# A change to a kernel

A Trainium2 kernel in raw Bass. Each change is traced through the code before it is run; then its result is given, and at the end why.

## The inputs

The reference program's inputs, by name, type and shape:

~~~text
x: float32 [16, 56, 128]
ctx_1024: float32 [16, 1500, 128]
mask_BxS2_bk0: bool [16, 1500]
mask_BxS_bk0: bool [16, 56]
g_xattn: float32 [2]
g_ffn: float32 [2]
L0_xattn_Wq: float32 [128, 1024]
L0_xattn_Wkv: float32 [128, 2048]
L0_xattn_Wout: float32 [1024, 128]
L0_xattn_bout: float32 [128]
L0_ffn_input_ids: int32 [2, 64]
L0_ffn_gate_w: float32 [16, 128]
L0_ffn_gate_b: float32 [16]
L0_ffn_w13: float32 [16, 128, 128]
L0_ffn_w2: float32 [16, 128, 64]
L0_ffn_w13_s: float32 [128, 128]
L0_ffn_w2_s: float32 [128, 64]
L1_xattn_Wq: float32 [128, 128]
L1_xattn_Wk: float32 [128, 128]
L1_xattn_Wv: float32 [128, 128]
L1_xattn_gru_wih: float32 [384, 128]
L1_xattn_gru_whh: float32 [384, 128]
L1_xattn_gru_bih: float32 [384]
L1_xattn_gru_bhh: float32 [384]
L1_xattn_slot_norm_w: float32 [128]
L1_xattn_input_norm_w: float32 [128]
L1_ffn_gate_w: float32 [128, 32]
L1_ffn_gate_b: float32 [32]
L1_ffn_w1: float32 [32, 128, 512]
L1_ffn_b1: float32 [32, 512]
L1_ffn_w2: float32 [32, 512, 128]
L1_ffn_b2: float32 [32, 128]
~~~

## The kernel

This version passes the check below. Parts that the changes do not touch are left out, as marked.

~~~python
from contextlib import ExitStack
import concourse.bass as bass
from concourse import mybir
F32 = mybir.dt.float32
BF16 = mybir.dt.bfloat16
I32 = mybir.dt.int32
U32 = mybir.dt.uint32
U8 = mybir.dt.uint8
ALU = mybir.AluOpType
ACT = mybir.ActivationFunctionType
AX = mybir.AxisListType
B, S, D, M = 16, 56, 128, 1500
T = B * S
HALF = T // 2
NT = T // 128
H, DH = 16, 64
QT = 128 // H
TILES = S // QT
BT = B * TILES
KB, KN = 4, M // 4
KP, KC = 125, 3
ITEMS = BT * KB
BIG = 1e30
NOTHING = BT
UNUSED = BT + 1
# ... lines 26 to 31 stand in the diff
QB = GB // 2
QS = QB * S
ITERS = 3
HB = 2 * QB
CH = CC // 2
PHASES = 2 * ITERS
KW = 129
WIDE = 96
E1, F1, TOP1, CAP = 32, 512, 2, 68
# ... lines 41 to 46 stand in the diff
    with ExitStack() as ctx:
        def sb(name, shape, dt=F32):
            return ctx.enter_context(nc.sbuf_tensor(name, shape, dt))
        def sem(name):
            return ctx.enter_context(nc.semaphore(name))
        mean_w = sb("mean_w", [128, 128])
        ones = sb("ones", [128, 128])
        ones_b = sb("ones_b", [128, 128], BF16)
        ident = sb("ident", [128, 128])
        before = sb("before", [128, 128])
# ... lines 57 to 61 left out
        gates_in = sb("gates_in", [128, 4])
        gates = sb("gates", [128, 4])
        bout = sb("bout", [128, 1])
        xT = sb("xT", [128, T])
        xln = sb("xln", [128, T])
# ... lines 67 to 70 left out
        MO = folded[:, H * 128:].rearrange("p (h j) -> p h j", h=H)
# ... lines 72 to 74 left out
        sumsq = sb("sumsq", [CP, B, CC])
# ... lines 76 to 84 left out
        rowsum = sb("rowsum", [BT, 1])
# ... lines 86 to 103 left out
        gw0 = sb("gw0", [128, E0])
        gb0 = sb("gb0", [128, E0])
        ws = sb("ws", [128, 2 * F0])
        w2s = sb("w2s", [F0, 128])
# ... lines 108 to 110 left out
        msk = sb("msk", [128, NT, E0])
        den = sb("den", [128, NT])
# ... lines 113 to 115 left out
        wq1 = sb("wq1", [128, 128])
        wk1 = sb("wk1", [128, 128])
        wv1 = sb("wv1", [128, 128])
        wih = sb("wih", [128, 3 * D])
        whh = sb("whh", [128, 3 * D])
        G1 = sb("G1", [128, 128])
        F1w = sb("F1w", [128, 3 * D])
        bih = sb("bih", [128, 3])
        bhh = sb("bhh", [128, 3])
        hb = sb("hb", [128, 3])
        wslot = sb("wslot", [128, 1])
        wkey = sb("wkey", [128, 1])
        wkey_s = sb("wkey_s", [128, 1])
# ... lines 129 to 133 left out
        gw1 = sb("gw1", [128, E1])
        gb1 = sb("gb1", [128, E1])
        b1T = sb("b1T", [128, E1, FC])
        b2T = sb("b2T", [128, E1])
# ... lines 138 to 151 left out
        early = early_w[:, :, :].rearrange("p e c -> p (e c)")
        def carve(n, where="region"):
            tile = {"region": region, "work": work, "early": early}[where]
            used[where] += n
            assert used[where] <= tile.shape[1]
            return tile[:, used[where] - n:used[where]]
        tilesT = carve(H * (T + 2 * QT)).rearrange("p (h s) -> p h s", h=H)
        wqT, wkT, wvT, wo = (carve(H // 2 * 128).rearrange("p (h i) -> p h i", i=128) for _ in range(4))
        msq2 = carve(2 * CC * 128)
        msq = [msq2[:, k * CC * 128:(k + 1) * CC * 128] for k in range(2)]
        zero = msq2[:, 0:SLOTS]
        padd6 = carve(CC // 2 * 128)
        padd = [carve(CC // 4 * 128, "work") for _ in range(2)]
# ... lines 165 to 167 left out
        mctx = [carve(CC * 128, "early") for _ in range(KEY_BUFS)]
# ... lines 169 to 171 left out
        key_sel = carve(B * B, "early")[:CP, :].rearrange("p (b j) -> p b j", b=B)
# ... lines 173 to 179 left out
        PT = carve(KC * 128, "work").rearrange("p (c r) -> p c r", c=KC)
        acc = carve(128, "work")
        On = carve(128, "work")
        ictx = [carve(KC * 128, w).rearrange("p (c d) -> p c d", c=KC) for w in ("region", "work")]
        ictxT = [carve(KN, "work") for _ in range(2)]
# ... lines 185 to 192 stand in the diff
        keysT = region[:, GB * CC * KW:GB * CC * KW + GB * M].rearrange("p (s m) -> p s m", s=GB)
        used["work"] = 0
        A = [carve(CC * S, "work").rearrange("p (c s) -> p c s", c=CC) for _ in range(2)]
# ... lines 196 to 201 left out
        xtok = folded[:, 0:T].rearrange("p (n d) -> p n d", n=NT)
        rtok = folded[:, T:2 * T].rearrange("p (n d) -> p n d", n=NT)
        ysr = folded[:, 2 * T:2 * T + SLOTS].rearrange("p (n d) -> p n d", n=ST)
# ... lines 205 to 208 left out
        ysT = carve(SLOTS, "work")
# ... lines 210 to 213 left out
        ps = ctx.enter_context(nc.psum_tensor("ps", [128, 8, 512], F32))
        ld_x = sem("ld_x")
        ld_attn = sem("ld_attn")
        ld_small = sem("ld_small")
        ld_mask = sem("ld_mask")
        ld_mctx = [sem(f"ld_mctx{k}") for k in range(KEY_BUFS)]
        ld_itemT = [sem(f"ld_itemT{k}") for k in range(2)]
        ld_item = [sem(f"ld_item{k}") for k in range(2)]
        ld_ffn0 = sem("ld_ffn0")
# ... lines 223 to 225 left out
        st_zero = sem("st_zero")
        st_xe = sem("st_xe")
        ld_xe = sem("ld_xe")
        st_ys = sem("st_ys")
# ... lines 230 to 245 left out
        key_sq = sem("key_sq")
        key_ss = sem("key_ss")
        key_add = sem("key_add")
        key_add3 = sem("key_add3")
        key_sum = sem("key_sum")
# ... lines 251 to 256 left out
        qa_mm = sem("qa_mm")
        qa_ev = sem("qa_ev")
        plan = sem("plan")
        plan_rs = sem("plan_rs")
        plan_rank = sem("plan_rank")
# ... lines 262 to 281 left out
        pair_ok = sem("pair_ok")
# ... lines 283 to 286 left out
        sc0_ok = sem("sc0_ok")
        rt0 = sem("rt0")
        comb_ok = sem("comb_ok")
# ... lines 290 to 295 stand in the diff
        e0_y = sem("e0_y")
        res1 = sem("res1")
        g1_mm = sem("g1_mm")
        g1_ev = sem("g1_ev")
        hb_ok = sem("hb_ok")
# ... lines 301 to 346 left out
        ye_ok = sem("ye_ok")
        yt_mm = sem("yt_mm")
        yt_ev = sem("yt_ev")
        out_s = sem("out_s")
        xe_dram = t["xe_scratch"]
        ys_dram = t["ys_scratch"]
        block = ctx.enter_context(nc.Block())
        def half(h):
            return slice(h * HALF, (h + 1) * HALF)
        def bcast(ap, n):
            return ap.unsqueeze(len(ap.shape)).to_broadcast([*ap.shape, n])
        def over_tiles(ap):
            return ap.unsqueeze(1).to_broadcast([ap.shape[0], NT, ap.shape[1]])
        def phases(eng, phase):
            for g in range(GROUPS):
                phase(g, 0, g * PHASES)
                with eng.Fori(0, ITERS - 1) as it:
                    for w in (1, 2):
                        phase(g, w, eng.snap(it * 2 + (g * PHASES + w)))
# ... lines 366 to 371 stand in the diff
            return w < PHASES - 1 or g + 1 < GROUPS
        @block.sync
        def _(sp):
            sp.dma_start(xT[:, :], t["xT"]).then_inc(ld_x, 16)
            for r in range(TILES):
                sp.dma_start(km8[r * B:(r + 1) * B, 0:M], t["kv_mask"]).then_inc(ld_mask, 16)
            sp.dma_start(qm8[:, :], t["q_mask"]).then_inc(ld_mask, 16)
            for dst, name in ((wqT, "wqT"), (wkT, "wkT"), (wvT, "wvT"), (wo, "wo")):
                sp.dma_start(dst, t[name]).then_inc(ld_attn, 16)
            ctx_b = t["ctx"].rearrange("b (p c) d -> b p (c d)", p=CP)
            def load_batch(dst, b, done):
                for p0, p1 in ((0, 112), (112, CP)):
# ... lines 384 to 389 stand in the diff
                    sp.wait_ge(key_add, i * KEY_BUFS + (k - KEY_BUFS + 1))
                    load_batch(mctx[k], i * KEY_BUFS + k, ld_mctx[k])
            sp.wait_ge(items_ok, 1)
            n = sp.value_load(item_n[0:1, 0:1], min_val=1, max_val=ITEMS)
            def load_item(j, k, values=True):
                blk = sp.value_load(item_blk[0:1, bass.ds(j, 1)], min_val=0, max_val=B * KB - 1)
                sp.wait_ge(s_mm, j + 1)
                sp.dma_start(ictxT[k], t["ctxT_blk"][bass.ds(blk, 1), :, :].rearrange("a p c -> (a p) c")).then_inc(ld_itemT[k], 16)
                sp.dma_start(mask_row[k][0:1, 0:KN], t["kv_blk"][bass.ds(blk, 1), :]).then_inc(ld_itemT[k], 16)
                if not values:
                    return
                sp.wait_ge(o_mm, j + 1)
                sp.dma_start(ictx[k][:KP, :, :], t["ctx_blk"][bass.ds(blk, 1), :, :].rearrange("a (p c) d -> (a p) c d", c=KC)).then_inc(ld_item[k], 16)
# ... lines 403 to 406 left out
            sp.wait_ge(y_mm, 2)
            for g in range(GROUPS):
                for s in range(GB):
                    if g:
                        sp.wait_ge(u_mm, (g * PHASES - 2) * QB + s + 1)
                    for p0, p1 in ((0, 112), (112, CP)):
                        sp.dma_start(keys[p0:p1, s, :, 0:128],
                                     ctx_b[g * GB + s, p0:p1, :].rearrange("p (c d) -> p c d", c=CC)).then_inc(ld_keys[s], 16)
                    sp.dma_start(keysT[:, s, :], t["ctxT"][g * GB + s]).then_inc(ld_keys[s], 16)
            sp.wait_ge(u_mm, GROUPS * PHASES * QB)
            for e in range(0, E1 - EARLY, 4):
                sp.dma_start(late_w[:, e:e + 4, :], t["w12"][:, EARLY + e:EARLY + e + 4, :]).then_inc(ld_late[e // 4], 16)
# ... lines 419 to 426 stand in the diff
        @block.gpsimd
        def _(gp):
            gp.memset(mean_w[:, :], 1.0 / D).then_inc(const, 1)
            gp.memset(ones[:, :], 1.0).then_inc(const, 1)
# ... lines 431 to 433 left out
            gp.memset(key_sel[:, :, :], 0.0).then_inc(const, 1)
            gp.memset(ident[:, :], 0.0).then_inc(const, 1)
            gp.wait_ge(const, 7)
            gp.affine_select(out=ident[:, :], in_=ident[:, :], compare_op=ALU.not_equal, fill=1.0, base=0,
                             pattern=[[-1, 128]], channel_multiplier=1).then_inc(const, 1)
            gp.affine_select(out=before[:, :], in_=ones[:, :], compare_op=ALU.is_gt, fill=0.0, base=0,
                             pattern=[[1, 128]], channel_multiplier=-1).then_inc(const, 1)
            gp.affine_select(out=bstep[:, :], in_=ones[:BT, 0:TILES - 1], compare_op=ALU.is_ge, fill=0.0,
                             base=-B, pattern=[[-B, TILES - 1]], channel_multiplier=1).then_inc(const, 1)
            gp.affine_select(out=key_sel[:, :, :], in_=key_sel[:, :, :], compare_op=ALU.not_equal, fill=1.0 / M,
                             base=0, pattern=[[1, B], [-1, B]], channel_multiplier=0).then_inc(const, 1)
# ... lines 445 to 461 left out
            gp.memset(zero, 0.0).then_inc(const, 1)
            gp.memset(tilesT[:, :, T:T + 2 * QT], 0.0).then_inc(const, 1)
            gp.wait_ge(const, CONSTS - 1)
# ... lines 465 to 480 stand in the diff
                    gp.wait_ge(key_add3, i * KEY_BUFS + (k + 1))
                    gp.tensor_tensor(padd6[:CP, :], mctx[k][:CP, 0:CC // 2 * 128], mctx[k][:CP, CC // 2 * 128:], ALU.add).then_inc(key_add, 1)
                    gp.wait_ge(key_add, i * KEY_BUFS + (k + 1))
                    gp.wait_ge(key_sum, i * KEY_BUFS + (k + 1))
                    gp.tensor_tensor(padd[k % 2][:CP, :], padd6[:CP, 0:CC // 4 * 128], padd6[:CP, CC // 4 * 128:], ALU.add).then_inc(key_add3, 1)
            gp.wait_ge(key_sq, B)
            gp.wait_ge(key_sum, B + 2)
# ... lines 488 to 499 stand in the diff
            def item_queries(j, k, loads):
                bt = gp.value_load(item_bt[0:1, bass.ds(j, 1)], min_val=0, max_val=BT)
                gp.wait_ge(ld_itemT[k], loads)
                gp.wait_ge(s_mm, j + 1)
                gp.tensor_copy(Qk[k].rearrange("p (h q) -> p h q", h=H), tilesT[:, :, bass.ds(bt * QT, QT)])
                gp.tensor_scalar(mask_b[k][0:1, 0:KN], mask_row[k][0:1, 0:KN], -1.0, BIG, ALU.add, ALU.mult).then_inc(q_tile, 1)
            item_queries(0, 0, 32)
            with gp.Fori(0, (n + 1) // 2) as i:
                item_queries(gp.snap(i * 2 + 1), 1, i * 32 + 32)
                item_queries(gp.snap(i * 2 + 2), 0, i * 32 + 64)
# ... lines 510 to 531 left out
            gp.memset(xeT[:, SLOTS:], 0.0).then_inc(wide_ok, 1)
            for k in range(2):
                gp.memset(hT[k][:, FC * CAP:], 0.0).then_inc(wide_ok, 1)
            gp.wait_ge(slot_ok, 2)
            gp.wait_ge(tok_ev, 4)
            for k in range(TOP1):
# ... lines 538 to 544 stand in the diff
                                          bass.IndirectOffsetOnAxis(ap=gidx[:, k, j:j + 1].bitcast(U32), axis=0)).then_inc(ld_yg, 16)
        @block.scalar
        def _(act):
            def ln(k):
                for h in range(2):
                    act.wait_ge(ln_cent, 2 * k + h + 1)
                    act.activation(sq[:, half(h)], cen[:, half(h)], ACT.Square).then_inc(ln_sq, 1)
                for h in range(2):
                    act.wait_ge(ln_var, 2 * k + h + 1)
# ... lines 554 to 575 stand in the diff
                act.wait_ge(m_neg, j + 1)
                act.activation(rescale[:, k:k + 1], m_before[:, k:k + 1], ACT.Exp, bias=m_minus[:, k:k + 1])
                act.activation(P, ps[:, k, 0:KN], ACT.Exp, bias=m_minus[:, k:k + 1],
                               accum_out=l_block[:, k:k + 1]).then_inc(p_exp, 1)
            def keep_result(j):
                dst = act.value_load(item_dst[0:1, bass.ds(j, 1)], min_val=0, max_val=UNUSED)
                act.wait_ge(ot_mm, j + 1)
                act.copy(tilesT[:, :, bass.ds(dst * QT, QT)], ps[:, 4, 0:128].rearrange("p (h q) -> p h q", h=H)).then_inc(ot_ev, 1)
# ... lines 584 to 586 left out
            with act.Fori(0, (n + 1) // 2) as i:
                for k in range(2):
# ... lines 589 to 591 left out
                    act.copy(PT[:KP].rearrange("p c r -> p (c r)"), ps[:KP, 2, 0:KC * 128]).then_inc(pt_ev, 1)
                    probabilities(j + 1, 1 - k)
                    keep_result(j)
            keep_result(act.snap((n + 1) // 2 * 2))
            act.wait_ge(key_ss, B + 2)
            act.activation(rms[:, :, :], sumsq[:, :, :], ACT.Sqrt, bias=eps_rms[:CP, :], scale=1.0 / D).then_inc(rk_sd, 1)
            ln(1)
            act.wait_ge(lg0_mm, 1)
            act.activation(sc0[:, :, :].rearrange("p n e -> p (n e)"), ps[:, 4, 0:NT * E0], ACT.Sigmoid).then_inc(sc0_ok, 1)
            for j in range(2 * (PAIRS + 1)):
                p = 128 if j // 2 < PAIRS else F0
                act.wait_ge(e0_mm, j + 1)
# ... lines 604 to 613 stand in the diff
                if not isinstance(u, int) or u * QB + s >= 2:
                    act.wait_ge(u_mm, u * QB + (s - 1))
                for c in range(CH):
                    q = h * CH + c
                    i = act.activation(A[a][:CP, q, :], ps[:CP, 2 + 2 * a + h, c * S:(c + 1) * S], ACT.Exp,
                                       bias=nb[:, a, q:q + 1], scale=rkey[:, b, q:q + 1], accum_out=sm[:, a, q:q + 1])
                i.then_inc(a_exp, 1)
            def gates_of(v):
                act.wait_ge(gate_mm, v + 1)
                act.activation(rt, ps[:, 0, 0:QS], ACT.Tanh, bias=hb[:, 0:1], scale=0.5).then_inc(gru_t, 1)
                act.activation(zt, ps[:, 0, QS:2 * QS], ACT.Tanh, bias=hb[:, 1:2], scale=0.5).then_inc(gru_t, 1)
# ... lines 625 to 648 left out
            for c in range(4):
                act.wait_ge(tok_mm, c + 1)
                j0, j1 = ((0, 4), (4, NT))[c % 2]
                dst = (xtok, rtok)[c // 2][:, j0:j1, :].rearrange("p n d -> p (n d)")
                act.copy(dst, ps[:, 4 + c, 0:(j1 - j0) * 128]).then_inc(tok_ev, 1)
            for c in range(5):
# ... lines 655 to 669 stand in the diff
                for h in range(2):
                    v.wait_ge(ln_mean, 2 * k + h + 1)
                    v.tensor_tensor(cen[:, half(h)], xT[:, half(h)], ps[:, h, 0:HALF], ALU.subtract).then_inc(ln_cent, 1)
                for h in range(2):
                    v.wait_ge(ln_sd, 2 * k + h + 1)
                    v.reciprocal(rstd[:, half(h)], rstd[:, half(h)]).then_inc(ln_rec, 1)
                for h in range(2):
                    v.wait_ge(ln_rec, 2 * k + h + 1)
                    v.tensor_tensor(xln[:, half(h)], cen[:, half(h)], rstd[:, half(h)], ALU.mult).then_inc(ln_out, 1)
            def chain(signal):
                count = [0]
                def step(ins, wait=True):
                    count[0] += 1
                    ins.then_inc(signal, 1)
                    if wait:
                        v.wait_ge(signal, count[0])
# ... lines 686 to 690 left out
            v.sem_inc(key_ss, 2)
            v.sem_inc(key_sum, 2)
            v.sem_inc(key_add3, 1)
            v.sem_inc(s_mm, 2)
# ... lines 695 to 700 stand in the diff
            step(v.tensor_reduce(act_q[:, :], keepq[:, :], AX.X, ALU.max))
            step(v.tensor_reduce(act_k[:, :], km8[:BT, 0:M].rearrange("p (k m) -> p k m", k=KB), AX.X, ALU.max))
            step(v.tensor_reduce(any_k[:, :], act_k[:, :], AX.X, ALU.max))
# ... lines 704 to 708 left out
            v.tensor_reduce(rowsum[:, :], active[:, :], AX.X, ALU.add).then_inc(plan_rs, 1)
# ... lines 710 to 721 left out
            for b in range(KB):
                step(v.tensor_scalar(lists_w[:, b, 0:1], btidx[:, :], -float(NOTHING), None, ALU.add), wait=False)
                step(v.tensor_scalar(lists_w[:, b, 2:3], btidx[:, :], -float(UNUSED), lastc[:, b:b + 1], ALU.add, ALU.mult))
            assert step.count[0] == PLAN_LISTS
            v.wait_ge(plan_rank, 2)
            step(v.tensor_scalar(rank[:, :], prefix[:, :], ps[:BT, 2, 0:1], None, ALU.add))
            for b in range(KB):
                v.tensor_scalar(hot_r[b][:BT, :], iota_r[:BT, :], rank[:, b:b + 1], active[:, b:b + 1],
                                ALU.is_equal, ALU.mult).then_inc(plan_hot, 1)
            v.tensor_tensor(keep_d[:BT, :].rearrange("p (b t q) -> p t b q", t=TILES, q=QT),
                            bcast(ident[:BT, 0:BT].rearrange("p (t b) -> p t b", t=TILES), QT),
# ... lines 733 to 743 stand in the diff
            step(v.tensor_scalar(item_dst[0:1, 1:ITEMS + 1], ps[0:1, 2, 8:8 + ITEMS], float(UNUSED), None, ALU.add))
            step(v.tensor_copy(item_blk[0:1, 0:ITEMS], ps[0:1, 5, 0:ITEMS]))
# ... lines 746 to 752 stand in the diff
            v.tensor_reduce(mean_rows[:, :], ps[:B, 3, 0:CC // 4 * 128].rearrange("p (c d) -> p d c", d=D), AX.X, ALU.add).then_inc(mean_ev, 1)
            def block_maximum(j, k):
                v.wait_ge(s_mm, j + 3)
                v.scalar_tensor_tensor(m_before[:, k:k + 1], m_run[:, :], not_first[:, bass.ds(j, 1)],
                                       first_neg[:, bass.ds(j, 1)], ALU.mult, ALU.add).then_inc(m_prev, 1)
                v.tensor_reduce(m_block[:, k:k + 1], ps[:, k, 0:KN], AX.X, ALU.max).then_inc(s_max, 1)
# ... lines 759 to 763 left out
            def accumulate(j, k):
# ... lines 765 to 769 left out
                v.wait_ge(o_mm, j + 3)
                v.scalar_tensor_tensor(acc, acc, rescale[:, k:k + 1], ps[:, 3, 0:128],
                                       ALU.mult, ALU.add).then_inc(acc_ok, 1)
# ... lines 773 to 778 stand in the diff
                for k in range(2):
                    j = v.snap(i * 2 + k)
                    block_maximum(j + 1, 1 - k)
                    accumulate(j, k)
            keep, base, part = cen, sq, rstd
            v.wait_ge(mean_mm, 1)
            v.tensor_copy(meanT[:, :], ps[:, 7, 0:B]).then_inc(mean_ev, 1)
            v.wait_ge(gates_ok, 1)
            step = chain(y_keep)
            step(v.tensor_tensor(gate_bout[:, :], bout[:, :], gates[:, 0:1], ALU.mult), wait=False)
# ... lines 789 to 813 left out
            step(v.tensor_tensor(msk[:, :, :], over_tiles(iota_e[:, 0:E0]), bcast(idxf[:, :, 0], E0), ALU.is_equal))
            for k in range(1, TOP0):
                step(v.tensor_tensor(hot[:, :, :], over_tiles(iota_e[:, 0:E0]), bcast(idxf[:, :, k], E0), ALU.is_equal))
                step(v.tensor_tensor(msk[:, :, :], msk[:, :, :], hot[:, :, :], ALU.add))
            step(v.tensor_tensor(msk[:, :, :], msk[:, :, :], sc0[:, :, :], ALU.mult))
# ... lines 819 to 828 stand in the diff
                if j >= 2:
                    v.wait_ge(e0_y, j - 1)
# ... lines 831 to 836 stand in the diff
                v.scalar_tensor_tensor(xT[:, half(h)], ps[:, 4 + h, 0:HALF], gates[:, 2:3], xT[:, half(h)],
# ... lines 838 to 847 stand in the diff
            def maxima(g, k, u, m):
                (s, h), a, b, n = divmod(m, 2), m // 2 % 2, g * GB + k * QB + m // 2, u * HB + m
                c = slice(h * CH, (h + 1) * CH)
                v.wait_ge(a_mm, n + 1)
                v.tensor_reduce(mx[:, a, c], ps[:CP, 2 + 2 * a + h, 0:CH * S].rearrange("p (c s) -> p c s", s=S),
                                AX.X, ALU.max).then_inc(a_max, 1)
# ... lines 854 to 1008 left out
        def _(pe):
# ... lines 1010 to 1021 left out
            for f, (left, right) in enumerate(((wqT, wkT), (wvT, wo))):
                for q in range(4):
# ... lines 1024 to 1026 left out
                    for m in range(4):
                        pair = 4 * (q // 2) + m
                        mm = pe.matmul(ps[:, 4 + q, m * 128:(m + 1) * 128], left[r0:r0 + DH, pair, :],
                                       right[r0:r0 + DH, pair, :], start=True, stop=True)
# ... lines 1031 to 1050 stand in the diff
                                            (2, 8, lambda b: lists_w[:, b, 2:3]), (6, 0, lambda b: first_w[:, b, :])):
                        rows = 128 if bank == 6 else 1
                        for blk in range(KB):
                            mm = pe.matmul(ps[:rows, bank, col:col + ITEMS], left(blk), hot_r[blk][:BT, :],
                                           start=(blk == 0), stop=(blk == KB - 1))
                    mm.then_inc(plan_list, 1)
# ... lines 1057 to 1068 left out
            with pe.Fori(0, (n + 1) // 2) as i:
                for k in range(2):
                    j = pe.snap(i * 2 + k)
                    pe.wait_ge(p_exp, j + 1)
                    for c in range(KC):
                        mm = pe.transpose(ps[:KP, 2, c * 128:(c + 1) * 128],
# ... lines 1075 to 1080 left out
                    for c in range(KC):
                        mm = pe.matmul(ps[:, 3, 0:128], PT[:KP, c, :], ictx[k][:KP, c, :], start=(c == 0), stop=(c == KC - 1))
# ... lines 1083 to 1089 left out
            for h in range(2):
                mm = pe.matmul(ps[:, h, 0:HALF], ones[:BT, :], keep_d[:BT, half(h)], start=True, stop=True)
# ... lines 1092 to 1094 left out
            pe.matmul(ps[:, 7, 0:B], MS[:, :], meanT[:, :], start=True, stop=True).then_inc(ymean_mm, 1)
            pe.wait_ge(ot_ev, last + 2)
            for h in range(2):
                for head in range(H):
                    mm = pe.matmul(ps[:, 5 + h, 0:HALF], MO[:, head, :], tilesT[:, head, half(h)],
                                   start=(head == 0), stop=(head == H - 1))
                mm.then_inc(y_mm, 1)
            ln(1)
            pe.wait_ge(ld_small, 16 * SMALL)
            pe.wait_ge(ln_out, 4)
# ... lines 1105 to 1134 stand in the diff
                    pe.wait_ge(e0_h, j + 1)
                else:
                    pe.wait_ge(e0_up, j + 1)
                w, x = (w2p[:, pair, :], hh[j % 2]) if pair < PAIRS else (w2s[:, :], hh[j % 2][:F0, :])
# ... lines 1139 to 1152 stand in the diff
                pe.wait_ge(q_ok, u + 1)
                pe.wait_ge(ld_keys[k * QB + s], (g + 1) * 48)
                if not isinstance(n, int) or n >= 4:
                    pe.wait_ge(a_exp, n - 3)
                for c in range(CH):
                    mm = pe.matmul(ps[:CP, 2 + 2 * a + h, c * S:c * S + WIDE],
                                   keysT[:, k * QB + s, :].rearrange("p (m c) -> p c m", c=CC)[:, h * CH + c, :],
                                   qT[:, k, s * S:s * S + WIDE], start=True, stop=True)
                mm.then_inc(a_mm, 1)
            def update(g, k, u, m):
# ... lines 1163 to 1168 left out
                for c in range(h * CH, (h + 1) * CH):
                    mm = pe.matmul(ps[:S, 6 + a, 0:KW], A[a][:CP, c, :], keys[:, k * QB + s, c, :],
# ... lines 1171 to 1173 left out
            def gru_start(v_, k):
# ... lines 1175 to 1181 left out
                for s in range(QB):
                    mm = pe.transpose(ps[:, 1, s * S:(s + 1) * S], UnN[:S, s, :], ident[:S, 0:S])
# ... lines 1184 to 1223 left out
            for j in range(NT):
                mm = pe.matmul(ps[:, 0, j * E1:(j + 1) * E1], xln[:, j * 128:(j + 1) * 128], gw1[:, :], start=True, stop=True)
            mm.then_inc(lg1_mm, 1)
            for c in range(4):
                src = (xln, xT)[c // 2]
                j0, j1 = ((0, 4), (4, NT))[c % 2]
                for j in range(j0, j1):
                    mm = pe.transpose(ps[:, 4 + c, (j - j0) * 128:(j - j0 + 1) * 128], src[:, j * 128:(j + 1) * 128], ident[:, :])
                mm.then_inc(tok_mm, 1)
            pe.wait_ge(rt1_hot, 1)
            for j in range(NT):
                for i in range(j + 1):
                    mm = pe.matmul(ps[:, 1, j * E1:(j + 1) * E1], before_b[:, :] if i == j else ones_b[:, :],
# ... lines 1237 to 1240 left out
            for c in range(5):
                if c >= 2:
                    pe.wait_ge(xe_ev, c - 1)
                for j in range(4 * c, min(4 * c + 4, ST)):
                    mm = pe.transpose(ps[:, 4 + c % 2, j % 4 * 128:(j % 4 + 1) * 128], xe[:, j, :], ident[:, :])
# ... lines 1246 to 1248 left out
            def hidden(e):
                if e == 0:
                    pe.wait_ge(ld_early, 16)
                    pe.wait_ge(wide_ok, 3)
                if e >= EARLY and (e - EARLY) % 4 == 0:
                    pe.wait_ge(ld_late[(e - EARLY) // 4], 16)
                pe.wait_ge(xe_ev, min(5, ((e + 1) * CAP - 1) // 512 + 1))
                if e >= 2:
                    pe.wait_ge(h_b, e - 1)
                for c in range(FC):
                    mm = pe.matmul(ps[:, e % 2, c * CAP:c * CAP + WIDE], weights(e)[:, c * 128:(c + 1) * 128],
                                   xeT[:, e * CAP:e * CAP + WIDE], start=True, stop=True)
                mm.then_inc(h_mm, 1)
            def result(e):
                g = e // 4
                if e % 4 == 0 and g >= 2:
                    pe.wait_ge(ye_ok, g - 1)
                pe.wait_ge(h_ok, e + 1)
                for c in range(FC):
# ... lines 1268 to 1273 stand in the diff
                    hidden(e + 1)
# ... lines 1275 to 1287 stand in the diff
def kernel(**inputs):
    import numpy as np
    import concourse.bacc as _bacc
# ... lines 1291 to 1293 left out
    def heads(w):
        return w.T.reshape(H // 2, 2 * DH, D).transpose(1, 0, 2)
    ctx = a["ctx_1024"]
    wkv = a["L0_xattn_Wkv"]
    w13 = a["L0_ffn_w13"]
# ... lines 1299 to 1342 left out
    tensors["ys_scratch"] = nc.dram_tensor("ys_scratch", (SLOTS, D), _mybir.dt.float32).ap()
# ... lines 1344 to 1347 left out
~~~

## The check

Each version is built for the chip and then run in the instruction-level simulator with its race detector on. The run must end, and the outputs must be finite and agree with the reference within bounds. A version can fail by a data race, a semaphore race, a deadlock, NaN or inf, wrong values, a read of memory that it has not written, or a refusal by the build. The simulator fills memory that was never written with NaN and refuses most reads of bytes that still belong to an earlier tile. The race detector takes semaphore waits and drains, with what follows from them, as order. Queue order serves between TensorE's matmuls and transposes, except in the row-tile case below; on another engine it does not order a compute instruction's write after an earlier compute instruction's read, whatever the distance. It also counts as data races, when nothing orders them, two engines on one PSUM bank and 32-partition quadrant, reads included; two matmuls from different row tiles of one tiling mode into one bank and quadrant; and two Pool instructions in which different Q7 cores both read or both write the same 16 partitions, the cores being counted from each operand's start partition. A wait on an engine's compute instruction covers its earlier compute instructions. Most reads of SBUF or PSUM bytes last written under another tensor's name are refused, padding included.

## Change 1, to the kernel above

~~~diff
--- before.py
+++ after.py
@@ -26,6 +26,7 @@
 KEY_BUFS = 4
 E0, F0, TOP0, ROUTE = 16, 64, 4, 2.5
 PAIRS = E0 // 2
+PARTS = 96
 CP, CC = 125, 12
 GB = 8
 GROUPS = B // GB
@@ -41,6 +42,7 @@
 FC = F1 // 128
 SLOTS = E1 * CAP
 ST = SLOTS // 128
+YC = (ST + 3) // 4
 TRASH = SLOTS
 EARLY = 8
 def build_program(nc, t):
@@ -185,8 +187,10 @@
         used["early"] = 0
         w13 = carve(2 * E0 * F0, "early").rearrange("p (g n) -> p g n", g=2)
         w2p = carve(PAIRS * 128, "early").rearrange("p (e d) -> p e d", e=PAIRS)
-        pair_sel = carve(PAIRS * 128, "early").rearrange("p (e d) -> p e d", e=PAIRS)
-        combT = carve(T, "early")
+        pair_sel = carve(PAIRS * 64, "early").bitcast(BF16).rearrange("p (e d) -> p e d", e=PAIRS)
+        combT = carve(T // 2, "early").bitcast(BF16)
+        parts = carve(NT * PARTS // 2, "early").bitcast(BF16).rearrange("p (n r) -> p n r", n=NT)
+        ident_b = carve(64, "early").bitcast(BF16)
         sg = [carve(HALF, "early") for _ in range(2)]
         hh = [carve(HALF, "early") for _ in range(2)]
         keys = region[:CP, 0:GB * CC * KW].rearrange("p (s c d) -> p s c d", s=GB, d=KW)
@@ -290,6 +294,7 @@
         combT_mm = sem("combT_mm")
         combT_ok = sem("combT_ok")
         e0_mm = sem("e0_mm")
+        e0_share = sem("e0_share")
         e0_act = sem("e0_act")
         e0_up = sem("e0_up")
         e0_h = sem("e0_h")
@@ -366,6 +371,8 @@
                 phase(g, PHASES - 1, g * PHASES + PHASES - 1)
         def quad(g, k):
             return slice((g * 2 + k) * QS, (g * 2 + k + 1) * QS)
+        def slot_rows_after(c):
+            return (min((c + 1) * 512, SLOTS) - 1) // (4 * CAP) * 4 + 3
         def loads_next(g, w):
             return w == 0 or (w == PHASES - 1 and g + 1 < GROUPS)
         def prepares(g, w):
@@ -384,6 +391,16 @@
                     sp.dma_start(dst[p0:p1, :], ctx_b[bass.ds(b, 1), p0:p1, :].rearrange("a p c -> (a p) c")).then_inc(done, 16)
             for k in range(KEY_BUFS):
                 load_batch(mctx[k], k, ld_mctx[k])
+            small = [(gates_in[:, 0:2], t["g_xattn"].to_broadcast([128, 2])),
+                     (gates_in[:, 2:4], t["g_ffn"].to_broadcast([128, 2])),
+                     (bout[:, :], t["bout"]), (gw0[:, :], t["gw0"]), (gb0[:, :], t["gb0"].to_broadcast([128, E0])),
+                     (ws[:, :], t["ws"]), (w2s[:, :], t["w2s"]), (wq1[:, :], t["wq1"]), (wk1[:, :], t["wk1"]),
+                     (wv1[:, :], t["wv1"]), (wih[:, :], t["wih"]), (whh[:, :], t["whh"]), (bih[:, :], t["bih"]),
+                     (bhh[:, :], t["bhh"]), (wslot[:, :], t["wslot"]), (wkey[:, :], t["wkey"]), (gw1[:, :], t["gw1"]),
+                     (gb1[:, :], t["gb1"].to_broadcast([128, E1])), (b1T[:, :, :], t["b1T"]), (b2T[:, :], t["b2T"])]
+            assert len(small) == SMALL
+            for dst, src in small:
+                sp.dma_start(dst, src).then_inc(ld_small, 16)
             with sp.Fori(1, B // KEY_BUFS) as i:
                 for k in range(KEY_BUFS):
                     sp.wait_ge(key_sq, i * KEY_BUFS + (k - KEY_BUFS + 1))
@@ -419,8 +436,10 @@
             sp.wait_ge(st_xe, 16 * TOP1 * NT)
             for j0, j1 in ((0, 8), (8, ST)):
                 sp.dma_start(xe[:, j0:j1, :], xe_dram[j0 * 128:j1 * 128, :].rearrange("(n p) d -> p n d", p=128)).then_inc(ld_xe, 16)
-            sp.wait_ge(yt_ev, 5)
-            sp.dma_start(ys_dram.rearrange("(n p) d -> p n d", p=128), ysr).then_inc(st_ys, 16)
+            for c in range(YC):
+                sp.wait_ge(yt_ev, c + 1)
+                j0, j1 = 4 * c, min(4 * c + 4, ST)
+                sp.dma_start(ys_dram[j0 * 128:j1 * 128, :].rearrange("(n p) d -> p n d", p=128), ysr[:, j0:j1, :]).then_inc(st_ys, 16)
             sp.wait_ge(out_s, 2 * NT)
             sp.dma_start(t["out"].rearrange("(n p) d -> p n d", p=128), xtok).then_inc(st_out, 16)
             sp.wait_ge(st_out, 16)
@@ -465,16 +484,6 @@
             gp.tensor_copy(before_b[:, :], before[:, :]).then_inc(const, 1)
             gp.wait_ge(const, CONSTS)
             gp.dma_start(xe_dram[0:SLOTS, :].rearrange("(p n) d -> p (n d)", p=128), zero).then_inc(st_zero, 16)
-            small = [(gates_in[:, 0:2], t["g_xattn"].to_broadcast([128, 2])),
-                     (gates_in[:, 2:4], t["g_ffn"].to_broadcast([128, 2])),
-                     (bout[:, :], t["bout"]), (gw0[:, :], t["gw0"]), (gb0[:, :], t["gb0"].to_broadcast([128, E0])),
-                     (ws[:, :], t["ws"]), (w2s[:, :], t["w2s"]), (wq1[:, :], t["wq1"]), (wk1[:, :], t["wk1"]),
-                     (wv1[:, :], t["wv1"]), (wih[:, :], t["wih"]), (whh[:, :], t["whh"]), (bih[:, :], t["bih"]),
-                     (bhh[:, :], t["bhh"]), (wslot[:, :], t["wslot"]), (wkey[:, :], t["wkey"]), (gw1[:, :], t["gw1"]),
-                     (gb1[:, :], t["gb1"].to_broadcast([128, E1])), (b1T[:, :, :], t["b1T"]), (b2T[:, :], t["b2T"])]
-            assert len(small) == SMALL
-            for dst, src in small:
-                gp.dma_start(dst, src).then_inc(ld_small, 16)
             with gp.Fori(0, B // KEY_BUFS) as i:
                 for k in range(KEY_BUFS):
                     gp.wait_ge(ld_mctx[k], i * 32 + 32)
@@ -488,12 +497,15 @@
             gp.wait_ge(plan_list, 1)
             gp.dma_start(w13, t["w13"]).then_inc(ld_ffn0, 16)
             gp.dma_start(w2p, t["w2p"]).then_inc(ld_ffn0, 16)
+            gp.tensor_copy(ident_b, ident[:, :]).then_inc(pair_ok, 1)
+            gp.memset(parts, 0.0).then_inc(pair_ok, 1)
             gp.memset(pair_sel, 0.0).then_inc(pair_ok, 1)
-            gp.wait_ge(pair_ok, 1)
-            gp.affine_select(out=pair_sel[:E0].rearrange("p e (a i) -> p e a i", a=2),
-                             in_=pair_sel[:E0].rearrange("p e (a i) -> p e a i", a=2),
-                             compare_op=ALU.not_equal, fill=1.0, base=0,
-                             pattern=[[-2, PAIRS], [-1, 2], [0, F0]], channel_multiplier=1).then_inc(pair_ok, 1)
+            gp.wait_ge(pair_ok, 3)
+            for r in range(0, PARTS, 32):
+                rows = pair_sel[r:r + E0].rearrange("p e (a i) -> p e a i", a=2)
+                gp.affine_select(out=rows, in_=rows, compare_op=ALU.not_equal, fill=1.0, base=0,
+                                 pattern=[[-2, PAIRS], [-1, 2], [0, F0]], channel_multiplier=1).then_inc(pair_ok, 1)
+            gp.wait_ge(pair_ok, 6)
             gp.wait_ge(items_ok, 1)
             gp.wait_ge(qa_ev, 2 * H)
             n = gp.value_load(item_n[0:1, 0:1], min_val=1, max_val=ITEMS)
@@ -538,7 +550,7 @@
                 for j in range(NT):
                     gp.indirect_dma_start(xe_dram, bass.IndirectOffsetOnAxis(ap=sidx[:, k, j:j + 1].bitcast(U32), axis=0),
                                           xtok[:, j, :], None).then_inc(st_xe, 16)
-            gp.wait_ge(st_ys, 16)
+            gp.wait_ge(st_ys, 16 * YC)
             for k in range(TOP1):
                 for j in range(NT):
                     gp.indirect_dma_start(yg[:, k, j * 128:(j + 1) * 128], None, ys_dram,
@@ -554,22 +566,31 @@
                     act.activation(rstd[:, half(h)], ps[:, 2 + h, 0:HALF], ACT.Sqrt, bias=eps_ln[:, :]).then_inc(ln_sd, 1)
             act.wait_ge(const, CONSTS)
             ln(0)
+            act.wait_ge(st_zero, 16)
+            def squares(i, k, b):
+                act.wait_ge(ld_mctx[k], i * 32 + 32)
+                act.wait_ge(key_ss, b + 1)
+                act.activation(msq[k % 2][:CP, :], mctx[k][:CP, :], ACT.Square).then_inc(key_sq, 1)
+            for k in range(KEY_BUFS // 2):
+                squares(0, k, k)
             for f in range(2):
                 for q in range(4):
                     act.wait_ge(fold_mm, 4 * f + q + 1)
                     dst = (G, MO)[f].rearrange("p (m a) j -> p a m j", a=2)[:, q % 2, 4 * (q // 2):4 * (q // 2) + 4, :]
                     act.activation(dst, ps[:, 4 + q, :].rearrange("p (m j) -> p m j", m=4), ACT.Copy, scale=(DH ** -0.5 if f == 0 else 1.0)).then_inc(fold_ev, 1)
-            act.wait_ge(st_zero, 16)
-            with act.Fori(0, B // KEY_BUFS) as i:
+            for k in range(KEY_BUFS // 2, KEY_BUFS):
+                squares(0, k, k)
+            def head_queries(b):
+                for h in range(2):
+                    act.wait_ge(qa_mm, b * 2 + (h + 1))
+                    act.copy(tilesT[:, bass.ds(b, 1), half(h)], ps[:, h, 0:HALF].unsqueeze(1)).then_inc(qa_ev, 1)
+            with act.Fori(1, B // KEY_BUFS) as i:
                 for k in range(KEY_BUFS):
-                    b = act.snap(i * KEY_BUFS + k)
-                    for h in range(2):
-                        act.wait_ge(qa_mm, b * 2 + (h + 1))
-                        act.copy(tilesT[:, bass.ds(b, 1), half(h)], ps[:, h, 0:HALF].unsqueeze(1)).then_inc(qa_ev, 1)
+                    head_queries((i - 1) * KEY_BUFS + k)
                 for k in range(KEY_BUFS):
-                    act.wait_ge(ld_mctx[k], i * 32 + 32)
-                    act.wait_ge(key_ss, i * KEY_BUFS + (k + 1))
-                    act.activation(msq[k % 2][:CP, :], mctx[k][:CP, :], ACT.Square).then_inc(key_sq, 1)
+                    squares(i, k, i * KEY_BUFS + k)
+            for b in range(B - KEY_BUFS, B):
+                head_queries(b)
             act.wait_ge(ld_small, 16 * SMALL)
             act.activation(gates[:, :], gates_in[:, :], ACT.Tanh).then_inc(gates_ok, 1)
             def probabilities(j, k):
@@ -604,10 +625,10 @@
                 if j >= 2:
                     act.wait_ge(e0_up, j - 1)
                 act.activation(sg[j % 2][:p, :], ps[:p, 2 * (j % 2), 0:HALF], ACT.Silu).then_inc(e0_act, 1)
+            act.wait_ge(g1_mm, 2)
+            act.copy(G1[:, :], ps[:, 6, 0:128]).then_inc(g1_ev, 1)
+            act.copy(F1w[:, :], ps[:, 7, 0:3 * D]).then_inc(g1_ev, 1)
             ln(2)
-            act.wait_ge(g1_mm, 2)
-            act.copy(G1[:, :], ps[:, 4, 0:128]).then_inc(g1_ev, 1)
-            act.copy(F1w[:, :], ps[:, 5, 0:3 * D]).then_inc(g1_ev, 1)
             def exponentials(g, k, u, m):
                 (s, h), a, b = divmod(m, 2), m // 2 % 2, g * GB + k * QB + m // 2
                 act.wait_ge(a_neg, u * HB + (m + 1))
@@ -655,15 +676,21 @@
                 w = min(512, SLOTS - 512 * c)
                 act.wait_ge(xe_mm, c + 1)
                 act.copy(xeT[:, 512 * c:512 * c + w], ps[:, 4 + c % 2, 0:w]).then_inc(xe_ev, 1)
+            def slot_rows(c):
+                j0, j1 = 4 * c, min(4 * c + 4, ST)
+                act.wait_ge(yt_mm, c + 1)
+                act.copy(ysr[:, j0:j1, :].rearrange("p n d -> p (n d)"), ps[:, 6 + c % 2, 0:(j1 - j0) * 128]).then_inc(yt_ev, 1)
             for e in range(E1):
                 act.wait_ge(h_b, e + 1)
                 if e >= 2:
                     act.wait_ge(ye_mm, e - 1)
                 act.activation(hT[e % 2][:, 0:FC * CAP], hx[e % 2].rearrange("p c n -> p (c n)"), ACT.Gelu).then_inc(h_ok, 1)
-            for c in range(5):
-                j0, j1 = 4 * c, min(4 * c + 4, ST)
-                act.wait_ge(yt_mm, c + 1)
-                act.copy(ysr[:, j0:j1, :].rearrange("p n d -> p (n d)"), ps[:, 6 + c % 2, 0:(j1 - j0) * 128]).then_inc(yt_ev, 1)
+                for c in range(YC):
+                    if slot_rows_after(c) + 2 == e:
+                        slot_rows(c)
+            for c in range(YC):
+                if slot_rows_after(c) + 2 >= E1:
+                    slot_rows(c)
         @block.vector
         def _(v):
             def ln(k):
@@ -695,6 +722,12 @@
             v.sem_inc(o_mm, 2)
             v.sem_inc(on_ok, 1)
             v.sem_inc(ot_ev, 1)
+            def key_squares(b, k):
+                v.wait_ge(key_sq, b + 1)
+                v.tensor_reduce(sumsq[:, bass.ds(b, 1), :], msq[k][:CP, :].rearrange("p (a c d) -> p a c d", a=1, d=D),
+                                AX.X, ALU.add).then_inc(key_ss, 1)
+            for b in range(KEY_BUFS):
+                key_squares(b, b % 2)
             step = chain(plan)
             v.wait_ge(ld_mask, 16 * (TILES + 1))
             step(v.tensor_copy(keepq[:, :], qm8[:, :]))
@@ -733,11 +766,7 @@
                             keepq[:, :].unsqueeze(1).unsqueeze(1).to_broadcast([BT, TILES, B, QT]), ALU.mult).then_inc(plan_hot, 1)
             v.wait_ge(fold_ev, 8)
             v.tensor_reduce(MS[:, :], MO.rearrange("p h j -> p j h"), AX.X, ALU.add).then_inc(fold_sum, 1)
-            def key_squares(b, k):
-                v.wait_ge(key_sq, b + 1)
-                v.tensor_reduce(sumsq[:, bass.ds(b, 1), :], msq[k][:CP, :].rearrange("p (a c d) -> p a c d", a=1, d=D),
-                                AX.X, ALU.add).then_inc(key_ss, 1)
-            for b in range(KEY_BUFS):
+            for b in range(KEY_BUFS, 2 * KEY_BUFS):
                 key_squares(b, b % 2)
             v.wait_ge(plan_list, 1)
             step(v.tensor_scalar(item_bt[0:1, 0:ITEMS], ps[0:1, 4, 0:ITEMS], float(NOTHING), None, ALU.add))
@@ -746,7 +775,7 @@
             step(v.tensor_scalar(not_first[:, 0:ITEMS], ps[:, 6, 0:ITEMS], -1.0, 1.0, ALU.mult, ALU.add))
             step(v.tensor_scalar(first_neg[:, 0:ITEMS], ps[:, 6, 0:ITEMS], -BIG, None, ALU.mult))
             v.tensor_scalar(item_n[:, :], ps[0:1, 2, 1:2], 1.0, None, ALU.max).then_inc(items_ok, 1)
-            with v.Fori(KEY_BUFS // 2, B // 2) as i:
+            with v.Fori(KEY_BUFS, B // 2) as i:
                 for k in range(2):
                     key_squares(v.snap(i * 2 + k), k)
             v.wait_ge(key_sum, B + 2)
@@ -773,6 +802,11 @@
                 v.wait_ge(acc_ok, j + 1)
                 v.wait_ge(rl_ok, j + 1)
                 v.tensor_scalar(On, acc, l_inv[:, :], None, ALU.mult).then_inc(on_ok, 1)
+            v.wait_ge(ld_small, 16 * SMALL)
+            v.tensor_scalar(hb[:, :], bih[:, :], 0.5, None, ALU.mult).then_inc(hb_ok, 1)
+            v.wait_ge(hb_ok, 1)
+            v.scalar_tensor_tensor(hb[:, :], bhh[:, :], 0.5, hb[:, :], ALU.mult, ALU.add).then_inc(hb_ok, 1)
+            v.tensor_scalar(wkey_s[:, :], wkey[:, :], float(D) ** -0.5, None, ALU.mult).then_inc(hb_ok, 1)
             n = v.value_load(item_n[0:1, 0:1], min_val=1, max_val=ITEMS)
             block_maximum(0, 0)
             with v.Fori(0, (n + 1) // 2) as i:
@@ -819,10 +853,16 @@
             step(v.tensor_reduce(den[:, :], msk[:, :, :], AX.X, ALU.add))
             step(v.reciprocal(den[:, :], den[:, :]))
             step(v.tensor_scalar(den[:, :], den[:, :], ROUTE, None, ALU.mult))
-            v.tensor_tensor(msk[:, :, :], msk[:, :, :], bcast(den[:, :], E0), ALU.mult).then_inc(comb_ok, 1)
+            step(v.tensor_tensor(msk[:, :, :], msk[:, :, :], bcast(den[:, :], E0), ALU.mult))
+            v.wait_ge(pair_ok, 6)
+            for r in range(0, PARTS, 32):
+                step(v.tensor_copy(parts[:, :, r:r + E0], msk[:, :, :]))
+                if r + 32 < PARTS:
+                    step(v.tensor_tensor(msk[:, :, :], msk[:, :, :], parts[:, :, r:r + E0], ALU.subtract))
+            v.sem_inc(comb_ok, 1)
             v.wait_ge(combT_mm, 1)
             for h in range(2):
-                v.tensor_copy(combT[:E0, half(h)], ps[:E0, 4 + h, 0:HALF]).then_inc(combT_ok, 1)
+                v.tensor_copy(combT[:PARTS, half(h)], ps[:PARTS, 6 + h, 0:HALF]).then_inc(combT_ok, 1)
             for j in range(2 * (PAIRS + 1)):
                 p = 128 if j // 2 < PAIRS else F0
                 v.wait_ge(e0_act, j + 1)
@@ -831,6 +871,7 @@
                 v.tensor_tensor(hh[j % 2][:p, :], sg[j % 2][:p, :], ps[:p, 2 * (j % 2) + 1, 0:HALF], ALU.mult).then_inc(e0_up, 1)
                 v.wait_ge(e0_up, j + 1)
                 if j // 2 < PAIRS:
+                    v.wait_ge(e0_share, j + 1)
                     v.tensor_tensor(hh[j % 2], hh[j % 2], ps[:, 6 + j % 2, 0:HALF], ALU.mult).then_inc(e0_h, 1)
             v.wait_ge(e0_y, 2 * (PAIRS + 1))
             for h in range(2):
@@ -838,10 +879,6 @@
                                        ALU.mult, ALU.add).then_inc(x_new, 1)
             v.wait_ge(x_new, 4)
             ln(2)
-            v.tensor_scalar(hb[:, :], bih[:, :], 0.5, None, ALU.mult).then_inc(hb_ok, 1)
-            v.wait_ge(hb_ok, 1)
-            v.scalar_tensor_tensor(hb[:, :], bhh[:, :], 0.5, hb[:, :], ALU.mult, ALU.add).then_inc(hb_ok, 1)
-            v.tensor_scalar(wkey_s[:, :], wkey[:, :], float(D) ** -0.5, None, ALU.mult).then_inc(hb_ok, 1)
             v.wait_ge(rk_ok, 1)
             v.wait_ge(ln_out, 6)
             v.wait_ge(hb_ok, 3)
@@ -1031,20 +1068,21 @@
                     mm.then_inc(fold_mm, 1)
             pe.wait_ge(fold_ev, 8)
             pe.wait_ge(ln_out, 2)
-            pe.wait_ge(plan_rs, 1)
-            pe.matmul(ps[:BT, 2, 0:1], before[:BT, 0:BT], rowsum[:, :], start=True, stop=True).then_inc(plan_rank, 1)
-            pe.matmul(ps[0:1, 2, 1:2], ones[:BT, 0:1], rowsum[:, :], start=True, stop=True).then_inc(plan_rank, 1)
             for i in range(B // KEY_BUFS):
+                for b in range(i * KEY_BUFS, (i + 1) * KEY_BUFS):
+                    pe.wait_ge(key_add3, b + 2)
+                    pe.matmul(ps[:B, 3, 0:CC // 4 * 128], key_sel[:, b, :], padd[b % 2][:CP, :],
+                              start=(b == 0), stop=(b == B - 1), skip_group_check=True).then_inc(key_sum, 1)
                 for head in range(i * KEY_BUFS, (i + 1) * KEY_BUFS):
                     for h in range(2):
                         if head:
                             pe.wait_ge(qa_ev, 2 * head - 1 + h)
                         pe.matmul(ps[:, h, 0:HALF], G[:, head, :], xln[:, half(h)], start=True, stop=True).then_inc(qa_mm, 1)
-                for b in range(i * KEY_BUFS, (i + 1) * KEY_BUFS):
-                    pe.wait_ge(key_add3, b + 2)
-                    pe.matmul(ps[:B, 3, 0:CC // 4 * 128], key_sel[:, b, :], padd[b % 2][:CP, :],
-                              start=(b == 0), stop=(b == B - 1), skip_group_check=True).then_inc(key_sum, 1)
                 if i == 0:
+                    pe.wait_ge(plan_rs, 1)
+                    pe.matmul(ps[:BT, 2, 0:1], before[:BT, 0:BT], rowsum[:, :], start=True, stop=True).then_inc(plan_rank, 1)
+                    pe.matmul(ps[0:1, 2, 1:2], ones[:BT, 0:1], rowsum[:, :], start=True, stop=True).then_inc(plan_rank, 1)
+                if i == 1:
                     pe.wait_ge(plan_hot, KB)
                     pe.wait_ge(plan, PLAN_LISTS)
                     for bank, col, left in ((4, 0, lambda b: lists_w[:, b, 0:1]), (5, 0, lambda b: lists_w[:, b, 1:2]),
@@ -1105,30 +1143,35 @@
             for j in range(NT):
                 mm = pe.matmul(ps[:, 4, j * E0:(j + 1) * E0], xln[:, j * 128:(j + 1) * 128], gw0[:, :], start=True, stop=True)
             mm.then_inc(lg0_mm, 1)
+            def hidden(j):
+                pair, h = divmod(j, 2)
+                p = 128 if pair < PAIRS else F0
+                if j >= 2:
+                    pe.wait_ge(e0_up, j - 1)
+                for g in range(2):
+                    w = w13[:, g, pair * 2 * F0:(pair + 1) * 2 * F0] if pair < PAIRS else ws[:, g * F0:(g + 1) * F0]
+                    mm = pe.matmul(ps[:p, 2 * (j % 2) + g, 0:HALF], w, xln[:, half(h)], start=True, stop=True)
+                mm.then_inc(e0_mm, 1)
+            def shares(j):
+                pair, h = divmod(j, 2)
+                if pair < PAIRS:
+                    if j >= 2:
+                        pe.wait_ge(e0_h, j - 1)
+                    pe.matmul(ps[:, 6 + j % 2, 0:HALF], pair_sel[:PARTS, pair, :], combT[:PARTS, half(h)],
+                              start=True, stop=True).then_inc(e0_share, 1)
+            pe.wait_ge(ld_ffn0, 32)
+            hidden(0)
+            hidden(1)
             pe.wait_ge(comb_ok, 1)
             for j in range(NT):
                 c = j * 128
                 for c0, c1 in ((c, min(c + 128, max(c, HALF))), (max(c, min(HALF, c + 128)), c + 128)):
                     if c1 > c0:
-                        mm = pe.transpose(ps[:E0, 4 + c0 // HALF, c0 % HALF:c0 % HALF + c1 - c0],
-                                          msk[c0 - c:c1 - c, j, :], ident[c0 - c:c1 - c, c0 - c:c1 - c])
+                        mm = pe.matmul(ps[:PARTS, 6 + c0 // HALF, c0 % HALF:c0 % HALF + c1 - c0],
+                                       parts[:, j, :], ident_b[:, c0 - c:c1 - c], start=True, stop=True)
             mm.then_inc(combT_mm, 1)
-            pe.wait_ge(ld_ffn0, 32)
-            pe.wait_ge(pair_ok, 2)
-            def shares(j):
-                pair, h = divmod(j, 2)
-                p = 128 if pair < PAIRS else F0
-                if j >= 2:
-                    pe.wait_ge(e0_up, j - 1)
-                    if j - 2 < 2 * PAIRS:
-                        pe.wait_ge(e0_h, j - 1)
-                for g in range(2):
-                    w = w13[:, g, pair * 2 * F0:(pair + 1) * 2 * F0] if pair < PAIRS else ws[:, g * F0:(g + 1) * F0]
-                    mm = pe.matmul(ps[:p, 2 * (j % 2) + g, 0:HALF], w, xln[:, half(h)], start=True, stop=True)
-                if pair < PAIRS:
-                    pe.wait_ge(combT_ok, 2)
-                    mm = pe.matmul(ps[:, 6 + j % 2, 0:HALF], pair_sel[:E0, pair, :], combT[:E0, half(h)], start=True, stop=True)
-                mm.then_inc(e0_mm, 1)
+            pe.wait_ge(combT_ok, 2)
+            shares(0)
             def down(j):
                 pair, h = divmod(j, 2)
                 if pair < PAIRS:
@@ -1139,14 +1182,16 @@
                 pe.matmul(ps[:, 4 + h, 0:HALF], w, x, start=(pair == 0), stop=(pair == PAIRS),
                           skip_group_check=True).then_inc(e0_y, 1)
             last = 2 * (PAIRS + 1)
-            shares(0)
             for j in range(last):
                 if j + 1 < last:
+                    if j:
+                        hidden(j + 1)
                     shares(j + 1)
                 down(j)
+            pe.wait_ge(e0_h, 2 * PAIRS)
+            pe.matmul(ps[:, 6, 0:128], wq1[:, :], wk1[:, :], start=True, stop=True).then_inc(g1_mm, 1)
+            pe.matmul(ps[:, 7, 0:3 * D], wv1[:, :], wih[:, :], start=True, stop=True).then_inc(g1_mm, 1)
             ln(2)
-            pe.matmul(ps[:, 4, 0:128], wq1[:, :], wk1[:, :], start=True, stop=True).then_inc(g1_mm, 1)
-            pe.matmul(ps[:, 5, 0:3 * D], wv1[:, :], wih[:, :], start=True, stop=True).then_inc(g1_mm, 1)
             pe.wait_ge(g1_ev, 2)
             def scores(g, k, u, m):
                 (s, h), a, n = divmod(m, 2), m // 2 % 2, u * HB + m
@@ -1268,6 +1313,13 @@
                     mm = pe.matmul(ps[:, 2 + g % 2, e % 4 * CAP:e % 4 * CAP + WIDE], weights(e)[:, F1 + c * 128:F1 + (c + 1) * 128],
                                    hT[e % 2][:, c * CAP:c * CAP + WIDE], start=(c == 0), stop=(c == FC - 1))
                 mm.then_inc(ye_mm, 1)
+            def slot_rows(c):
+                pe.wait_ge(ye_ok, slot_rows_after(c) // 4 + 1)
+                if c >= 2:
+                    pe.wait_ge(yt_ev, c - 1)
+                for j in range(4 * c, min(4 * c + 4, ST)):
+                    mm = pe.transpose(ps[:, 6 + c % 2, j % 4 * 128:(j % 4 + 1) * 128], ysT[:, j * 128:(j + 1) * 128], ident[:, :])
+                mm.then_inc(yt_mm, 1)
             hidden(0)
             for e in range(E1):
                 if e + 1 < E1 and e % 4 != 3:
@@ -1275,13 +1327,12 @@
                 result(e)
                 if e + 1 < E1 and e % 4 == 3:
                     hidden(e + 1)
-            pe.wait_ge(ye_ok, E1 // 4)
-            for c in range(5):
-                if c >= 2:
-                    pe.wait_ge(yt_ev, c - 1)
-                for j in range(4 * c, min(4 * c + 4, ST)):
-                    mm = pe.transpose(ps[:, 6 + c % 2, j % 4 * 128:(j % 4 + 1) * 128], ysT[:, j * 128:(j + 1) * 128], ident[:, :])
-                mm.then_inc(yt_mm, 1)
+                for c in range(YC):
+                    if slot_rows_after(c) + 1 == e:
+                        slot_rows(c)
+            for c in range(YC):
+                if slot_rows_after(c) + 1 >= E1:
+                    slot_rows(c)
 SMALL = 20
 CONSTS = 27
 PLAN_LISTS = 34
~~~

### Trace

1. The diff, in order.
 - Constants PARTS=96 and YC.
 - `early` carving: `pair_sel`, `combT`, `parts`, `ident_b` as BF16 views; `sg`/`hh` shift.
 - New semaphore `e0_share`; helper `slot_rows_after`.
 - sp: the 20 small loads move here from gp; the ys store becomes YC pieces.
 - gp: `ident_b`, `parts`, `pair_sel` are filled, `pair_ok` reaches 6; `st_ys` is awaited at 16*YC.
 - act: squares 0,1 before the folds and 2,3 after; head queries run one group behind; G1/F1w are read from banks 6,7 before ln(2); `slot_rows` moves inside the expert loop.
 - v: key_squares 0..3 before the plan, 4..7 after MS, loop from 8; `hb`/`wkey_s` earlier; weights split into three bf16 parts; combT from banks 6,7; a wait on `e0_share`.
 - PE: key sums before heads, rank matmuls after group 0, lists after group 1; `hidden` split from `shares`; matmul with `ident_b` in place of the transposes; g1 in banks 6,7; `slot_rows` inside the loop.

2. Space in `early`. w13 2048, w2p 1024, pair_sel 512, combT 448, parts 7*96/2=336, ident_b 64, sg 896, hh 896: 6224 words, against 6784 before. The views fit: 512 words are 1024 bf16 = 8*128, and 336 words are 672 = 7*96. All are views of the same tensor, so names stay.

3. Could gp's new fills hit live `mctx` bytes? parts lies at words 4032..4368, inside mctx[2] (3072..4608). gp first waits `key_sq` B, which covers act's reads. Its own padd6 reads are covered by its `key_add` waits, and the mctx DMAs by `ld_mctx`. Closed.

4. Pool core rule. The three fills start at partition 0. The affine_selects start at 0, 32 and 64 with 16 rows each, so core 0 handles partitions 0-15, 32-47, 64-79. The memset wrote 32-47 with core 2; `gp.wait_ge(pair_ok, 3)` stands between. Later Pool work follows `gp.wait_ge(pair_ok, 6)`. The three selects share no 16-partition group. 3+3 is 6. The mask counts channels of each row slice, which gives expert 2e+a at row r+2e+a, the forecast assuming that channels count from the operand's start, as the stated core rule does.

5. Start-up cycle test. act: squares 0,1 need key_ss 1,2, given by `v.sem_inc(key_ss, 2)`. Folds need only PE. squares 2,3 need key_ss 3,4, from v's reductions 0,1, which precede the plan. v's reductions 2,3 need squares 2,3, behind fold_mm 8, and PE's folds need fold evacuations, its earlier ln(0) and the `ld_attn` loads. v's own ln(0) stands in an omitted part; act has passed ln(0) before squares in any case. `st_zero` comes from gp after CONSTS, and keeps the squares off `zero`. No cycle.

6. PE group 0: key sums 0..3 need gp's additions with two credits on key_sum; heads 1..3 wait for qa_ev of the preceding head, from act's i=1 head_queries, which precede squares 4..7. Then plan_rs, and rank. Group 1: sums 4..7 need the reload after key_sq 1..4 and key_add. Head 5 needs the evacuation of head 4, which act issues after squares 4..7. squares 7 needs key_ss 8, reduction 5. Is reduction 5 behind plan_list? No: `for b in range(KEY_BUFS, 2 * KEY_BUFS)` stands before `v.wait_ge(plan_list, 1)`; it needs only plan_rank and fold_ev. squares 10 needs reduction 8, in v's loop after plan_list, by which time PE needs only evacuations up to head 6. The last group ends with head queries 12..15, so qa_ev reaches 32. No hang.

7. Banks there: bank 3 takes key sums and is idle since ln_out 2. Bank 2 takes rank, then the list columns from 8, and PE waits plan_hot KB, which follows v's rank read. Banks 4..6 were evacuated by fold_ev 8.

8. Small loads on SP: plain fp32 copies with broadcast sources, awaited at the full 320, so intermediate counts do not matter. v waits for 320 before hb, then hb_ok 1 before the in-place update, and hb_ok 3 later.

9. Weight split. msk is rounded into columns 0..15, subtracted, rounded into 32..47, subtracted, rounded into 64..79. Every step waits for the last. The other columns are zero by the memset and `v.wait_ge(pair_ok, 6)`. PE computes parts.T @ ident_b: one nonzero term each, so the PSUM value is a bf16 number and combT keeps it exactly. A K=96 matmul with the ones in pair_sel sums the three parts to near fp32. Shape [96,128]x[128,n], n at most 128, in banks 6/7; column chunks split at 448. For tile 3, c=384: 64 columns in bank 6, 64 in bank 7.

10. PE no longer waits for pair_ok. It waits comb_ok, raised by v after both pair_ok 6 and the chain's last wait, so pair_sel, ident_b and parts are ordered. Banks 6/7 had y and mean results; v consumed those before ln(1), so ln_out 4 covers them.

11. Expert pipeline. hidden(0) writes banks 0,1 and hidden(1) banks 2,3 after ln_out 4, which covers ln(1)'s reads. j=2: hidden waits e0_up 1, which implies e0_act 1, so both bank readers are done. shares(2) waits e0_h 1, v's read of bank 6. shares(0) waits combT_ok 2, both copies out of 6/7. v waits e0_share j+1 before multiplying. Middle j=8: v's write of hh[0] waits e0_y 7, down(6). Last: j=16,17 have no share; down waits e0_up 17,18. e0_share and e0_h total 16. act's Silu 0 follows its sc0 sigmoid, so comb_ok does not depend on it. down(0)'s clearing of bank 4 comes after comb_ok, past the sc0 read.

12. G1/F1w: PE waits e0_h 16, v's last read of banks 6 and 7, then writes them. act copies before ln(2); PE waits g1_ev 2 before updates reuse the banks. ln(2) needs neither side late. No circle.

13. Tail: slot_rows_after gives 7, 15, 23, 31, 31. PE emits c=0 after result(8), c=1 after result(16), c=2 after result(24), c=3,4 at the end. Waits ye_ok 2, 4, 6, 8, 8: groups 0,1 cover columns 0..543, more than 512. act emits at e=9, 17, 25, end; yt_mm c+1 comes from PE work needing h_ok 9, already given. c=2 waits yt_ev 1, c=4 waits yt_ev 3: met. Could v's ye_ok 2 stand behind h_b work of expert 10, whose hidden follows slot_rows(0)? The vector loop is left out; the ninth result is already past and hidden(9) issued, so an evacuation in the next expert's turn is free.

14. ysr is now written while experts still run. It lies in folded 1792..3968, away from xtok and rtok; xe, hx and hT stand in omitted lines. The five stores each wait yt_ev c+1, and gp waits 80.

15. Weighing: every printed count closes. The riskiest new access is PE's read of parts, ident_b and pair_sel, closed by `v.wait_ge(pair_ok, 6)` before `v.sem_inc(comb_ok, 1)`. The remaining doubt is the omitted vector loop and the aliases near ysr. A pass is forecast.

Verdict before the run: it passes the check (chance of passing: 77 in 100).

### Result

The version passed the check.

## Why change 1 passed

A near version failed with a data race:

~~~text
RaceCondition: Serialization hazard (Pool instruction with Q7 core 0 reading SBUF partitions 32-47 then Pool instruction with Q7 core 2 reading SBUF partitions 32-47): the earlier instruction is Pool instruction #72 and engine Pool is only synchronized with Pool instructions through #70 when the current instruction issues; two Q7 cores both reading, or both writing, the same 16 SBUF partitions at the same time can corrupt data and hang the Pool engine (seen on trn2 hardware). Make the Pool engine wait for the earlier instruction's completion before it issues the current one.
Earlier instruction:
[cut]
~~~

From that version to this one:

~~~diff
--- before.py
+++ after.py
@@ -506,4 +506,5 @@
                 gp.affine_select(out=rows, in_=rows, compare_op=ALU.not_equal, fill=1.0, base=0,
                                  pattern=[[-2, PAIRS], [-1, 2], [0, F0]], channel_multiplier=1).then_inc(pair_ok, 1)
+            gp.wait_ge(pair_ok, 6)
             gp.wait_ge(items_ok, 1)
             gp.wait_ge(qa_ev, 2 * H)
~~~

The easiest place to break is the Pool queue just after the new select loop. `pair_sel[r:r + E0]` starts at partition 32 in its second trip, and cores are counted from the operand's start, so Q7 core 0 reads and writes partitions 32-47. A 128-partition Pool instruction starting at 0 serves those rows with core 2. The next such reader printed is the `gp.tensor_copy` of `tilesT` in `item_queries`.

The near version lacked `gp.wait_ge(pair_ok, 6)` before `gp.wait_ge(items_ok, 1)`. Its message names core 0 reading 32-47 in Pool instruction #72, then core 2 reading the same rows, with Pool synchronized only through #70. Likely #70 is the last fill covered by `gp.wait_ge(pair_ok, 3)`, #72 the select at r=32, and the later one the `tilesT` copy; the cut message does not name them.

Three fills and three selects each add 1, so 6 means that all are complete. The wait for 3, between the fills and the selects, orders memset before select, and the three selects touch disjoint groups (0-15, 32-47, 64-79). The rule on two cores reading the same 16 partitions comes from the check and the message; the Trainium skill's GPSIMD page adds that consecutive Pool instructions are no barrier between cores.

On a chip. No chip run of this version is shown, and a pass in the simulator leaves that open.

The trace in hindsight. Step 4 decided it: it counted the cores from each operand's start, found core 0 against core 2 on 32-47, and quoted the wait for 6. Step 15 then named PE's read of `parts` as the riskiest access, not this one.

Step 6 is false in "it needs only plan_rank and fold_ev". Reduction 5 also needs `v.wait_ge(key_sq, b + 1)` at 6, so squares(5), which stands behind head queries 0..3 on act, and the earlier `ld_mask` wait. Those are met, so no cycle follows.

Steps 10, 13 and 14 leaned on left-out lines: the consumers of banks 6 and 7, the vector expert loop, and the aliases near `ysr`. The pass settles these for the check.

To carry over. When a Pool compute instruction is added on an operand that starts above partition 0, count its cores from that start and look for a completion wait or a drain before the next Pool instruction in which another core also reads, or also writes, those 16 partitions, even on an unrelated tensor.
